# A change to a kernel

A Trainium2 kernel in raw Bass. Each change is traced through the code before it is run; then its result is given, and at the end why.

## The inputs

From the reference program:

~~~python
kernel_name = 'mk_gnn_resnorm_d2_gnn_r64_6d0bc6'
~~~

The reference program's inputs, by name, type and shape:

~~~text
x: float32 [100000, 64]
src: int32 [25000]
dst: int32 [25000]
edge_attr_32: float32 [25000, 32]
edge_weight: float32 [25000]
edge_weight_n2: float32 [25000]
L0_gnn_W: float32 [64, 64]
L0_gnn_b: float32 [64]
L0_gnn_deg_coeff: float32 [2]
L0_gnn_coeff_param: float32 [3]
L0_gnn_scale_param: float32 [1]
L1_gnn_We1: float32 [64, 160]
L1_gnn_be1: float32 [64]
L1_gnn_We2: float32 [64, 64]
L1_gnn_be2: float32 [64]
L1_gnn_Wn1: float32 [64, 128]
L1_gnn_bn1: float32 [64]
L1_gnn_Wn2: float32 [64, 64]
L1_gnn_bn2: float32 [64]
~~~

## The kernel

This version passes the check below. Parts that the changes do not touch are left out, as marked.

~~~python
import concourse.bass as bass
from concourse import mybir
from contextlib import ExitStack
F32 = mybir.dt.float32
I32 = mybir.dt.int32
ALU = mybir.AluOpType
ACT = mybir.ActivationFunctionType
AXX = mybir.AxisListType.X
class Chain:
    def __init__(self, eng, sem):
        self.eng, self.sem, self.n, self.passed = eng, sem, 0, 0
    def mark(self, ins):
        ins.then_inc(self.sem, 1)
        self.n += 1
        return self.n
    def need(self, n):
        self.eng.wait_ge(self.sem, self.passed + n)
        self.eng.nop(nofuse=True)
    def step(self, ins):
        self.need(self.mark(ins))
def wait(eng, sem, value):
    if isinstance(value, int) and value <= 0:
        return
    eng.wait_ge(sem, value)
    eng.nop(nofuse=True)
LAG = 5
def over_groups(eng, groups, body, chain=None, per_pass=0):
    pairs = (groups - LAG) // 2
    assert LAG + 2 * pairs == groups
    for i in range(LAG):
        body(i, i % 2, i // 2)
    n = chain.n if chain else 0
    with eng.Fori(0, pairs) as k:
        if chain:
            chain.passed = k * per_pass
        body(k * 2 + LAG, LAG % 2, k + LAG // 2)
        body(k * 2 + LAG + 1, (LAG + 1) % 2, k + (LAG + 1) // 2)
    if chain:
        assert chain.n - n == per_pass, chain.n - n
        chain.n, chain.passed = n + pairs * per_pass, 0
    for i in range(groups, groups + LAG):
        body(i, i % 2, i // 2)
def gnn(nc, x, src, dst, edge_attr, edge_w, edge_w2, W, b, deg_coeff, coeff_param, scale_param,
        We1, be1, We2, be2, Wn1, bn1, Wn2, bn2, out):
    N, F = x.shape
    E, EF = edge_attr.shape
    P = 128
    T = -(-E // P)
    G = 4
    GROUPS = T // G
    assert T == GROUPS * G
    FULL = E // T
    REST = E - FULL * T
    assert FULL == P - 1
    TRASH = N
    R = 8
    CH = P * R
    HALF = GROUPS
    B_STEP = -(-(N - CH - HALF * CH) // (HALF - 1))
    B0 = N - CH - (HALF - 1) * B_STEP
    assert B0 <= HALF * CH and B_STEP <= CH
    EPS_LN, EPS_SIM = 1e-5, 1e-8
    ZR = -(-(N + P) // (GROUPS * P)) * P
    sums = nc.dram_tensor("prop_sums", [GROUPS * ZR, F], F32, kind="Internal").ap()
    aggs = nc.dram_tensor("message_sums", [GROUPS * ZR, F], F32, kind="Internal").ap()
    src_rows = nc.dram_tensor("src_rows", [1 + T, P], F32, kind="Internal").ap()
    ctx = ExitStack()
    with ctx:
        def sb(name, shape, dt=F32):
            return ctx.enter_context(nc.sbuf_tensor(name, shape, dt))
        def ps(name):
            return ctx.enter_context(nc.psum_tensor(name, [P, 512], F32))
        def sem(name):
            return ctx.enter_context(nc.semaphore(name))
        ident = sb("ident", [P, P])
        lower = sb("lower", [P, P])
        ones = sb("ones", [1, P])
        no_src = sb("no_src", [1, P])
        lane = sb("lane", [P, 1])
        wt = sb("wt", [P, 9, P])
        w2x = sb("w2x", [P, F])
        wmean = sb("wmean", [P, 1])
        w2c = sb("w2c", [P, F])
        w2z = sb("w2z", [P, F])
        wh_w = sb("wh_w", [P, P])
        wc_w = sb("wc_w", [P, F])
        z_w = sb("z_w", [P, P])
        n2_w = sb("n2_w", [P, P])
        brow = sb("brow", [P, F])
        brow_c = sb("brow_c", [P, F])
        zrow = sb("zrow", [P, F])
        be2_row = sb("be2_row", [P, F])
        bn2_row = sb("bn2_row", [P, F])
        bn2_c = sb("bn2_c", [P, F])
        zrow8 = sb("zrow8", [1, R, F])
        n2row8 = sb("n2row8", [1, R, F])
        rmean = sb("rmean", [P, 3])
        be1_col = sb("be1_col", [F, 1])
        bn1_col = sb("bn1_col", [P, 1])
        par = sb("par", [P, 6])
        pe_ = sb("par_e", [P, 8])
        cs = sb("cs", [P, 3])
        src_i = sb("src_i", [P, T], I32)
        dst_i = sb("dst_i", [P, T], I32)
        src_f = sb("src_f", [P, T])
        dst_f = sb("dst_f", [P, T])
        base = sb("base", [P, T])
        ew = sb("ew", [P, T])
        ew2 = sb("ew2", [P, T])
        tmp_a = sb("tmp_a", [P, T])
        tmp_b = sb("tmp_b", [P, T])
        gat_idx = sb("gat_idx", [P, T + 2 * G, 2], I32)
        off_trash = sb("off_trash", [P, T])
        sct_idx = sb("sct_idx", [P, T], I32)
        ef = sb("ef", [P, T, EF])
        srct = sb("srct", [P, 2, P])
        y_all = sb("y_all", [P, T, 2 * F])
        stage = y_all[:, 0:9, :]
        gi = [sb(f"gi{q}", [P, G, 2], I32) for q in range(2)]
        si = [sb(f"si{q}", [P, G], I32) for q in range(2)]
        xg = [sb(f"xg{q}", [P, G, 2 * F]) for q in range(2)]
        xt = sb("xt", [P, G * P])
        efg = sb("efg", [P, P])
        eft = sb("eft", [P, P])
        ht = sb("ht", [F, G * P])
        srcb = sb("srcb", [P, G, P])
        same = [sb(f"same{q}", [P, G, P]) for q in range(2)]
        before = sb("before", [P, G, P])
# ... lines 129 to 141 left out
        NE = 2 * G
# ... lines 143 to 155 left out
        zero = sb("zero", [P, ZR // P * F])
# ... lines 157 to 160 left out
        sums_zero = sem("sums_zero"); aggs_zero = sem("aggs_zero"); ef_in = sem("ef_in")
        wt_ps = sem("wt_ps"); wt_set = sem("wt_set"); weights_set = sem("weights_set")
        srct_ps = sem("srct_ps"); srct_set = sem("srct_set"); src_rows_out = sem("src_rows_out")
        exps = sem("exps"); exp_in = sem("exp_in"); idx_set = sem("idx_set"); src_f_set = sem("src_f_set")
# ... lines 165 to 170 left out
        a_gi = sem("a_gi"); a_xg = [sem("a_xg0"), sem("a_xg1")]
# ... lines 172 to 185 left out
        def min_int(a, b):
            return min(a, b) if isinstance(a, int) else a
        def live(i):
            return not isinstance(i, int) or 0 <= i < GROUPS
        def grp(i):
            return bass.ds(i * G, G)
        def per_edge(a):
            return a[0:FULL * T].rearrange("(p t) -> p t", t=T), a[FULL * T:E].rearrange("(a t) -> a t", a=1)
        def row(a, n=P):
            return a.rearrange("(a f) -> a f", a=1).to_broadcast([n, a.shape[0]])
        N_EDGE = 8
        N_WEIGHT = 22
        block = ctx.enter_context(nc.Block())
        @block.sync
        def _(sp):
            sp.wait_ge(pads_set, 1)
            for a, t in ((src, src_i), (dst, dst_i), (edge_w, ew), (edge_w2, ew2)):
                whole, rest = per_edge(a)
                sp.dma_start(t[0:FULL, :], whole).then_inc(edges_in, 16)
                sp.dma_start(t[FULL:P, 0:REST], rest).then_inc(edges_in, 16)
            sp.dma_start(par[:, 0:3], row(coeff_param)).then_inc(params_in, 16)
            sp.dma_start(par[:, 3:4], row(scale_param)).then_inc(params_in, 16)
            sp.dma_start(par[:, 4:6], row(deg_coeff)).then_inc(params_in, 16)
            loads = [(w2x[0:F, :], W), (w2x[F:P, :], W), (stage[0:F, 0, :], We1[:, 0:P])]
            loads += [(stage[0:F, 1 + j, EF * j:EF * (j + 1)], We1[:, P:P + EF]) for j in range(G)]
            loads += [(stage[0:F, 5, 0:F], We2), (stage[0:F, 6, :], Wn1),
                      (stage[0:F, 7, 0:F], Wn1[:, 0:F]), (stage[F:P, 7, F:P], Wn1[:, 0:F]),
                      (stage[0:F, 8, 0:F], Wn2), (stage[F:P, 8, F:P], Wn2),
                      (brow[:, :], row(b)), (be2_row[:, :], row(be2)), (bn2_row[:, :], row(bn2)),
                      (be1_col[:, :], be1.rearrange("(f a) -> f a", a=1)),
                      (bn1_col[0:F, :], bn1.rearrange("(f a) -> f a", a=1)),
                      (bn1_col[F:P, :], bn1.rearrange("(f a) -> f a", a=1))]
            sp.wait_ge(zero_set, 2)
            for to, of in loads:
                sp.dma_start(to, of).then_inc(weights_in, 16)
            assert len(loads) == N_WEIGHT - 3
            sp.dma_start(sums.rearrange("(c p r) f -> p c (r f)", p=P, c=GROUPS),
                         zero[:, :].unsqueeze(1).to_broadcast([P, GROUPS, ZR // P * F])).then_inc(sums_zero, 16)
            sp.dma_start(ef[0:FULL, :, :], edge_attr[0:FULL * T, :].rearrange("(p t) f -> p t f", t=T)).then_inc(ef_in, 16)
            sp.dma_start(ef[FULL:P, 0:REST, :], edge_attr[FULL * T:E, :].rearrange("(a t) f -> a t f", a=1)).then_inc(ef_in, 16)
            sp.wait_ge(srct_set, 1)
            sp.dma_start(src_rows[0:1, :], no_src[:, :]).then_inc(src_rows_out, 16)
            sp.dma_start(src_rows[1:1 + P, :], srct[:, 0, :]).then_inc(src_rows_out, 16)
            sp.dma_start(src_rows[1 + P:1 + T, :], srct[0:T - P, 1, :]).then_inc(src_rows_out, 16)
            sp.wait_ge(src_rows_out, 48)
            def chunk(a, r0):
                return a[bass.ds(r0, CH), :].rearrange("(p r) f -> p (r f)", r=R)
            def load_srcb(row0, sem_in):
                sp.dma_start(srcb[:, :, :].rearrange("p g e -> p (g e)"),
                             src_rows[bass.ds(row0, G), :].rearrange("(a g) e -> a (g e)", a=1)
                             .to_broadcast([P, G * P])).then_inc(sem_in, 16)
            def load_chunk(i, d0, row_of):
                if live(i):
                    wait(sp, xd_t, i + d0)
                    sp.dma_start(xd[:, :], chunk(x, row_of(i))).then_inc(xd_in, 16)
            def store_chunk(i, d0, row_of):
                if live(i - 5):
                    wait(sp, od_set, i - 5 + d0 + 1)
                    wait(sp, od_out, (i - 5 + d0) * 16)
                    sp.dma_start(chunk(out, row_of(i - 5)), od[:, :]).then_inc(od_out, 16)
            def body_a(i, q, h):
                load_chunk(i, 0, lambda n: n * CH)
                if live(i - 1):
                    wait(sp, a_same, i - 1)
                    load_srcb((i - 1) * G + 1, a_srcb)
                store_chunk(i, 0, lambda n: n * CH)
                if live(i):
                    sp.dma_start(aggs[bass.ds(i * ZR, ZR), :].rearrange("(p r) f -> p (r f)", p=P), zero[:, :])\
                      .then_inc(aggs_zero, 16)
            def body_b(i, q, h):
                load_chunk(i, HALF, lambda n: n * B_STEP + B0)
                if live(i - 2):
                    wait(sp, b_same, i - 2)
                    load_srcb((i - 2) * G + 1, b_srcb)
                store_chunk(i, HALF, lambda n: n * B_STEP + B0)
            def body_c(i, q, h):
                if live(i):
                    wait(sp, c_eq, i)
                    load_srcb(i * G, c_srcb)
# ... lines 265 to 269 left out
            sp.wait_ge(od_out, 16 * 2 * HALF)
        @block.gpsimd
        def _(pool):
            ch = Chain(pool, pool_chain)
            ch.step(nc.gpsimd.memset(ident[:, :], 0.0))
            ch.step(nc.gpsimd.affine_select(out=ident[:, :], in_=ident[:, :], compare_op=ALU.not_equal, fill=1.0,
                                            base=0, pattern=[[-1, P]], channel_multiplier=1))
            ch.step(nc.gpsimd.memset(lower[:, :], 1.0))
            ch.step(nc.gpsimd.affine_select(out=lower[:, :], in_=lower[:, :], compare_op=ALU.is_gt, fill=0.0,
                                            base=0, pattern=[[-1, P]], channel_multiplier=1))
            ch.step(nc.gpsimd.iota(lane[:, :], pattern=[[0, 1]], base=N, channel_multiplier=1,
                                   allow_small_or_imprecise_dtypes=True))
            ch.step(nc.gpsimd.memset(no_src[:, :], -1.0))
            nc.gpsimd.memset(ones[:, :], 1.0).then_inc(consts_set, 1)
            def gather(to, table, index, done):
                nc.gpsimd.indirect_dma_start(to, None, table, bass.IndirectOffsetOnAxis(ap=index, axis=0))\
                    .then_inc(done, 16)
            def add(table, q, j, tile, acc):
                wait(pool, acc, tile * 16)
                nc.gpsimd.indirect_dma_start(table, bass.IndirectOffsetOnAxis(ap=si[q][:, j:j + 1], axis=0),
                                             sm[q][:, j, :], None, compute_op=ALU.add).then_inc(acc, 16)
            def gather_both(table, q, j, done):
                gather(xg[q][:, j, 0:F], table, gi[q][:, j, 0:1], done[q])
                gather(xg[q][:, j, F:2 * F], table, gi[q][:, j, 1:2], done[q])
            def body_a(i, q, h):
                if live(i):
                    wait(pool, a_gi, i + 1)
                    wait(pool, a_xt_ps, i - 1)
                if live(i - 5):
                    wait(pool, a_sum, i - 5 + 1)
                for j in range(G):
                    if live(i):
                        gather_both(x, q, j, a_xg)
                    if live(i - 5):
                        add(sums, 1 - q, j, (i - 5) * G + j, a_acc)
                if isinstance(i, int) and i == 4:
                    pool.wait_ge(sums_zero, 16)
            over_groups(pool, GROUPS, body_a)
            pool.wait_ge(a_acc, 16 * T)
            def body_b(i, q, h):
                if live(i):
                    wait(pool, b_gi, i + 1)
                    wait(pool, b_v, i - 1)
                if live(i - 5):
                    wait(pool, b_sum, i - 5 + 1)
                for j in range(G):
                    if live(i):
                        gather_both(sums, q, j, b_pg)
                    if live(i - 5):
                        add(aggs, 1 - q, j, (i - 5) * G + j, b_acc)
                if isinstance(i, int) and i == 4:
                    pool.wait_ge(aggs_zero, 16 * GROUPS)
            over_groups(pool, GROUPS, body_b)
            pool.wait_ge(b_acc, 16 * T)
            def body_c(i, q, h):
                if live(i):
                    wait(pool, c_gi, i + 1)
                    wait(pool, c_xt_ps, i - 1)
                if live(i - 3):
                    wait(pool, c_out, i - 3 + 1)
                    wait(pool, c_idx, i - 3 + 1)
                for j in range(G):
                    if live(i):
                        gather(xg[q][:, j, F:2 * F], aggs, gi[q][:, j, 0:1], c_ag[q])
                    if live(i - 3):
                        wait(pool, c_sct[j % 2], ((i - 3) * (G // 2) + j // 2) * 16)
                        nc.gpsimd.indirect_dma_start(out, bass.IndirectOffsetOnAxis(ap=si[1 - q][:, j:j + 1], axis=0),
                                                     sm[1 - q][:, j, :], None, bounds_check=N - 1, oob_is_err=False)\
                            .then_inc(c_sct[j % 2], 16)
                if isinstance(i, int) and i == 2:
                    pool.wait_ge(od_out, 16 * 2 * HALF)
            over_groups(pool, GROUPS, body_c)
            for done in c_sct:
                pool.wait_ge(done, 16 * T // 2)
        @block.tensor
        def _(pe):
            mm, tr = nc.tensor.matmul, nc.tensor.transpose
            pe.wait_ge(consts_set, 1)
            pe.wait_ge(src_f_set, 1)
            tr(p_t[:, 0:P], src_f[:, 0:P], ident[:, :])
            tr(p_t[0:T - P, P:2 * P], src_f[:, P:T], ident[:, :]).then_inc(srct_ps, 1)
            pe.wait_ge(weights_in, 16 * (N_WEIGHT - 3))
            for k in range(9):
                last = tr((p_w, p_z, p_s)[k // 4][:, (k % 4) * P:(k % 4 + 1) * P], stage[:, k, :], ident[:, :])
            last.then_inc(wt_ps, 1)
            pe.wait_ge(weights_set, 2)
            def dense_in(d):
                wait(pe, xd_in, d * 16 + 16)
                wait(pe, xdt_set, d)
                for k in range(4):
                    last = tr(p_d[:, k * P:(k + 1) * P], xd[:, k * P:(k + 1) * P], ident[:, :])
                last.then_inc(xd_t, 1)
            def with_row(p, left, right, biases):
                for k in range(4):
                    s = slice(k * P, (k + 1) * P)
                    mm(p[:, s], left[:, s], right, start=True, stop=False)
                    last = mm(p[:, s], ones[:, :], biases[:, 2 * k:2 * k + 2, :].rearrange("a r f -> a (r f)"),
                              start=False, stop=True)
                return last
            def dense_z(d):
                wait(pe, xdt_set, d + 1)
                wait(pe, x1d_set, d)
                with_row(p_e, xdt, z_w[:, :], zrow8).then_inc(zd_ps, 1)
            def dense_t(d, q):
                wait(pe, x1d_set, d + 1)
                wait(pe, x1t_set, d)
                for k in range(4):
                    last = tr(p_x[:, k * P:(k + 1) * P], x1d[q][:, k * P:(k + 1) * P], ident[:, :])
                last.then_inc(x1d_t, 1)
            def dense_h(d):
                wait(pe, x1t_set, d + 1)
                mm(p_t[:, :], wt[:, 7, :], x1t[:, :], start=True, stop=True).then_inc(hd_ps, 1)
            def dense_o(d):
                wait(pe, hd_set, d + 1)
                wait(pe, vd_set, d)
                with_row(p_o, hd, n2_w[:, :], n2row8).then_inc(od_ps, 1)
            def group_sum(p, q, done):
                for j in range(G):
                    last = mm(p[:, j * F:(j + 1) * F], same[q][:, j, :], msg[:, j, :], start=True, stop=True)
                last.then_inc(done, 1)
            def body_a(i, q, h):
                d = i - 3
                if live(i):
# ... lines 393 to 395 left out
                    for j in range(G):
                        last = tr(p_t[:, j * P:(j + 1) * P], xg[q][:, j, :], ident[:, :])
                    last.then_inc(a_xt_ps, 1)
                if live(d):
                    wait(pe, a_sum, i - 3)
# ... lines 401 to 409 left out
                if live(i):
# ... lines 411 to 413 left out
                    for j in range(G):
# ... lines 415 to 417 left out
                        last = mm(p_s[:, j * F:(j + 1) * F], lhs, wc_w[:, :], start=True, stop=True)
                    last.then_inc(a_wh_ps, 1)
                if live(i - 1):
                    dense_z(i - 1)
                if live(d):
                    dense_o(d)
            def body_b(i, q, h):
                g, d = i - 2, i - 3 + HALF
                if live(g):
                    wait(pe, b_x1, g + 1)
                    wait(pe, hd_set, d)
                    for j in range(G):
                        tr(p_t[:, j * P:(j + 1) * P], x1e[:, j, :], ident[:, :])
                    wait(pe, b_ef, g + 1)
                    wait(pe, x1t_set, min_int(d, 2 * HALF))
                    tr(p_x[:, 0:P], efg[:, :], ident[:, :]).then_inc(b_xt_ps, 1)
                if live(i):
                    dense_in(i + HALF)
                if live(i - 3):
                    wait(pe, b_xt, min_int(g + 1, GROUPS))
                    dense_t(d, 1 - q)
                if live(g):
                    wait(pe, b_xt, g + 1)
                    wait(pe, b_h, g)
                    for j in range(G):
                        s = slice(j * P, (j + 1) * P)
                        mm(p_w[0:F, s], wt[:, 0, 0:F], xt[:, s], start=True, stop=False)
                        last = mm(p_w[0:F, s], wt[:, 1 + j, 0:F], eft[:, :], start=False, stop=True)
                    last.then_inc(b_h_ps, 1)
                if live(i - 3):
                    dense_h(d)
                if live(i - 1):
                    dense_z(i - 1 + HALF)
                if live(g):
                    wait(pe, b_h, g + 1)
                    wait(pe, b_m0, g)
                    for j in range(G):
                        last = mm(p_z[:, j * F:(j + 1) * F], ht[:, j * P:(j + 1) * P], wt[0:F, 5, 0:F],
                                  start=True, stop=True)
                    last.then_inc(b_m_ps, 1)
                if live(i - 3):
                    dense_o(d)
                    wait(pe, b_m, i - 3 + 1)
                    wait(pe, b_same, i - 3 + 1)
                    wait(pe, b_sum, i - 3)
                    group_sum(p_s, 1 - q, b_sum_ps)
            def body_c(i, q, h):
                if live(i):
# ... lines 466 to 468 left out
                    for j in range(G):
                        last = tr(p_t[:, j * P:(j + 1) * P], xg[q][:, j, :], ident[:, :])
                    last.then_inc(c_xt_ps, 1)
                    wait(pe, c_xt, i + 1)
                    wait(pe, c_h, i)
                    mm(p_w[0:F, :], wt[:, 6, 0:F], xt[:, :], start=True, stop=True).then_inc(c_h_ps, 1)
                    wait(pe, c_h, i + 1)
                    wait(pe, c_v, i)
                    for j in range(G):
                        last = mm(p_z[:, j * F:(j + 1) * F], ht[:, j * P:(j + 1) * P], n2_w[0:F, 0:F],
                                  start=True, stop=True)
                    last.then_inc(c_o_ps, 1)
            over_groups(pe, GROUPS, body_a)
            over_groups(pe, GROUPS, body_b)
            over_groups(pe, GROUPS, body_c)
        @block.scalar
        def _(act):
            A = nc.scalar.activation
            act.wait_ge(exp_in, 1)
            A(pe_[:, 0:4], pe_[:, 0:4], ACT.Exp)
            A(tmp_a[:, :], tmp_a[:, :], ACT.Exp).then_inc(exps, 1)
            act.wait_ge(exps, 1)
            A(pe_[:, 3:4], pe_[:, 3:4], ACT.Ln, bias=1.0)
            A(tmp_a[:, :], tmp_a[:, :], ACT.Ln, bias=1.0).then_inc(exps, 1)
            act.wait_ge(srct_ps, 1)
            nc.scalar.copy(srct[:, 0, :], p_t[:, 0:P])
            nc.scalar.copy(srct[0:T - P, 1, :], p_t[0:T - P, P:2 * P]).then_inc(srct_set, 1)
            act.wait_ge(wt_ps, 1)
            nc.scalar.copy(wt[:, 0:4, :].rearrange("p k f -> p (k f)"), p_w[:, :])
            nc.scalar.copy(wt[:, 4:8, :].rearrange("p k f -> p (k f)"), p_z[:, :])
            nc.scalar.copy(wt[:, 8, :], p_s[:, 0:P]).then_inc(wt_set, 1)
            act.wait_ge(wt_set, 1)
            nc.scalar.copy(ht[0:1, 0:1], be1_col[0:1, :]).then_inc(weights_set, 1)
            A(xt[0:1, 0:1], be1_col[0:1, :], ACT.Silu)
            def copy_gi(i, q, done):
                nc.scalar.copy(gi[q][:, :, :], gat_idx[:, grp(i), :]).then_inc(done, 1)
            def dense_xt(d):
                wait(act, xd_t, d + 1)
                wait(act, zd_ps, d)
                nc.scalar.copy(xdt[:, :], p_d[:, :]).then_inc(xdt_set, 1)
            def dense_sq(d):
                wait(act, zd_ps, d + 1)
                wait(act, var1_set, d)
                A(sqd[:, :], p_e[:, :], ACT.Square).then_inc(sqd_set, 1)
            def dense_x1t(d):
                wait(act, x1d_t, d + 1)
                wait(act, hd_ps, d)
                nc.scalar.copy(x1t[:, :], p_x[:, :]).then_inc(x1t_set, 1)
            def dense_silu(d):
                wait(act, hd_ps, d + 1)
                wait(act, od_ps, d)
                A(hd[:, :], p_t[:, :], ACT.Silu, bias=bn1_col[:, :]).then_inc(hd_set, 1)
            def dense_sqv(d):
                wait(act, vd_set, d + 1)
                wait(act, var2_set, d)
                A(sqv[:, :], vd[:, :], ACT.Square).then_inc(sqv_set, 1)
            def keep_sum(p, g, q, sum_ps, acc, done):
                wait(act, sum_ps, g + 1)
                wait(act, acc, (g - 1) * (16 * G))
                nc.scalar.copy(si[q][:, :], sct_idx[:, grp(g)])
                nc.scalar.copy(sm[q][:, :, :].rearrange("p g f -> p (g f)"), p[:, 0:G * F]).then_inc(done, 1)
            def body_a(i, q, h):
                if live(i):
                    wait(act, a_xt_ps, i + 1)
                    wait(act, a_wh_ps, i)
                    nc.scalar.copy(xt[:, :], p_t[:, :]).then_inc(a_xt, 1)
                    copy_gi(i + 2, q, a_gi)
                if live(i - 3):
# ... lines 537 to 551 left out
            def body_b(i, q, h):
                g = i - 2
                if live(i - 1):
                    wait(act, b_xt_ps, i - 1)
                    nc.scalar.copy(efg[:, :], ef[:, grp(i - 1), :].rearrange("p g f -> p (g f)")).then_inc(b_ef, 1)
                if live(g):
                    wait(act, b_xt_ps, g + 1)
                    wait(act, b_h_ps, g)
                    nc.scalar.copy(xt[:, :], p_t[:, :])
                    nc.scalar.copy(eft[:, :], p_x[:, 0:P]).then_inc(b_xt, 1)
                    nc.scalar.copy(y_all[:, grp(g), 0:F], x1e[:, :, 0:F]).then_inc(b_keep, 1)
                if live(i - 3):
                    dense_x1t(i - 3 + HALF)
                    wait(act, b_m0, i - 3 + 1)
                    wait(act, b_sum_ps, i - 3)
                    A(msg[:, :, :], prod[:, :, :], ACT.Silu).then_inc(b_m, 1)
                if live(g):
                    wait(act, b_h_ps, g + 1)
                    wait(act, b_m_ps, g)
                    A(ht[:, :], p_w[0:F, :], ACT.Silu, bias=be1_col[:, :]).then_inc(b_h, 1)
                if live(i - 3):
                    dense_silu(i - 3 + HALF)
                if live(i - 4):
                    dense_sqv(i - 4 + HALF)
                if live(i):
                    wait(act, b_v, i + 1)
                    wait(act, b_var, i)
                    A(sq[:, :, :], wh[:, :, :], ACT.Square).then_inc(b_sq, 1)
                    copy_gi(i + 2, q, b_gi)
                if live(i - 1):
                    dense_sq(i - 1 + HALF)
                if live(i):
                    dense_xt(i + HALF)
                if live(i - 3):
                    keep_sum(p_s, i - 3, 1 - q, b_sum_ps, b_acc, b_sum)
            def body_c(i, q, h):
                if live(i):
                    wait(act, c_xt_ps, i - 1)
                    nc.scalar.copy(xg[q][:, :, 0:F], y_all[:, grp(i), 0:F]).then_inc(c_x1, 1)
                if live(i - 1):
                    wait(act, c_v, i)
                    wait(act, c_var, i - 1)
                    A(sq[:, :, 0:F], wh[:, :, 0:F], ACT.Square).then_inc(c_sq, 1)
                if live(i):
                    wait(act, c_xt_ps, i + 1)
                    wait(act, c_h_ps, i)
                    nc.scalar.copy(xt[:, :], p_t[:, :]).then_inc(c_xt, 1)
                    wait(act, c_h_ps, i + 1)
                    wait(act, c_o_ps, i)
                    A(ht[:, :], p_w[0:F, :], ACT.Silu, bias=bn1_col[0:F, :]).then_inc(c_h, 1)
                    copy_gi(i + 2, q, c_gi)
            def first_gi(done):
                copy_gi(0, 0, done)
                copy_gi(1, 1, done)
            act.wait_ge(idx_set, 1)
            first_gi(a_gi)
            over_groups(act, GROUPS, body_a)
            act.wait_ge(a_acc, 16 * T)
            first_gi(b_gi)
            over_groups(act, GROUPS, body_b)
            act.wait_ge(b_acc, 16 * T)
            first_gi(c_gi)
            over_groups(act, GROUPS, body_c)
        @block.vector
        def _(dve):
            V = nc.vector
            TT, TS, STT = V.tensor_tensor, V.tensor_scalar, V.scalar_tensor_tensor
            V.memset(src_i[96:P, :], N + P - 1)
            V.memset(dst_i[96:P, :], 0)
            V.memset(ew[96:P, :], 0.0)
            V.memset(ew2[96:P, :], 0.0).then_inc(pads_set, 1)
            V.memset(ef[96:P, :, :], 0.0).then_inc(zero_set, 1)
            V.memset(zero[:, :], 0.0)
            V.memset(stage, 0.0).then_inc(zero_set, 1)
            ch = Chain(dve, dve_chain)
            ch.step(V.memset(wh_w[:, :], 0.0))
            ch.step(V.memset(z_w[:, :], 0.0))
            ch.step(V.memset(wc_w[:, :], 0.0))
            ch.step(V.memset(n2_w[:, :], 0.0))
            dve.wait_ge(consts_set, 1)
            dve.wait_ge(edges_in, 16 * N_EDGE)
            V.tensor_copy(src_f[:, :], src_i[:, :]).then_inc(src_f_set, 1)
            dve.wait_ge(src_f_set, 1)
            ch.step(V.tensor_copy(dst_f[:, :], dst_i[:, :]))
            V.memset(gat_idx[:, T:T + 2 * G, :], 0)
            TS(gat_idx[:, 0:T, 0], src_f[:, :], float(N - 1), None, ALU.min)
            TS(gat_idx[:, 0:T, 1], dst_f[:, :], float(N - 1), None, ALU.min).then_inc(idx_set, 1)
            ch.step(TS(off_trash[:, :], src_f[:, :], lane[:, :], None, ALU.subtract))
            dve.wait_ge(params_in, 48)
            ch.step(TS(ew2[:, :], ew2[:, :], par[:, 4:5], par[:, 5:6], ALU.mult, ALU.add))
            ch.step(TS(tmp_b[:, :], ew2[:, :], -1.0, None, ALU.mult))
            ch.step(TT(tmp_a[:, :], ew2[:, :], tmp_b[:, :], ALU.min))
            ch.step(V.tensor_reduce(pe_[:, 4:5], par[:, 0:3], AXX, ALU.max))
            ch.step(TS(pe_[:, 0:3], par[:, 0:3], pe_[:, 4:5], None, ALU.subtract))
            ch.step(TS(pe_[:, 5:6], par[:, 3:4], -1.0, None, ALU.mult))
            TT(pe_[:, 3:4], pe_[:, 5:6], par[:, 3:4], ALU.min).then_inc(exp_in, 1)
            dve.wait_ge(exps, 2)
            ch.step(STT(tmp_b[:, :], ew2[:, :], 0.0, tmp_a[:, :], ALU.max, ALU.add))
            ch.step(TT(base[:, :], tmp_b[:, :], ew[:, :], ALU.mult))
            ch.step(TT(tmp_b[:, :], src_f[:, :], dst_f[:, :], ALU.not_equal))
            ch.step(TT(base[:, :], base[:, :], tmp_b[:, :], ALU.mult))
            ch.step(STT(pe_[:, 6:7], par[:, 3:4], 0.0, pe_[:, 3:4], ALU.max, ALU.add))
            ch.step(V.tensor_reduce(pe_[:, 5:6], pe_[:, 0:3], AXX, ALU.add))
            ch.step(V.reciprocal(pe_[:, 7:8], pe_[:, 5:6]))
            ch.step(TS(cs[:, :], pe_[:, 0:3], pe_[:, 7:8], pe_[:, 6:7], ALU.mult, ALU.mult))
            dve.wait_ge(weights_in, 16 * (N_WEIGHT - 3))
            def centre(to, of, mean):
                ch.step(V.tensor_reduce(mean, of, AXX, ALU.add))
                ch.step(TS(mean, mean, 1.0 / F, None, ALU.mult))
                ch.step(TS(to, of, mean, None, ALU.subtract))
            centre(w2c[:, :], w2x[:, :], wmean[:, :])
            centre(brow_c[:, :], brow[:, :], rmean[:, 0:1])
            centre(bn2_c[:, :], bn2_row[:, :], rmean[:, 1:2])
            ch.step(TS(zrow[:, :], brow_c[:, :], cs[:, 2:3], None, ALU.mult))
            for r in range(R):
                V.tensor_copy(zrow8[:, r, :], zrow[0:1, :])
                ch.step(V.tensor_copy(n2row8[:, r, :], bn2_c[0:1, :]))
            ch.step(TT(w2z[:, :], ident[:, 0:F], ident[:, F:P], ALU.add))
            ch.step(TS(w2z[:, :], w2z[:, :], -1.0 / F, None, ALU.add))
            ch.step(STT(w2z[:, :], w2c[:, :], cs[:, 2:3], w2z[:, :], ALU.mult, ALU.add))
            for lo, hi in ((0, F), (F, P)):
                V.tensor_copy(wh_w[lo:hi, lo:hi], w2x[lo:hi, :])
                ch.step(V.tensor_copy(z_w[lo:hi, lo:hi], w2z[lo:hi, :]))
            ch.step(V.tensor_copy(wc_w[F:P, :], w2c[F:P, :]))
            dve.wait_ge(wt_set, 1)
            for lo, hi in ((0, F), (F, P)):
                centre(n2_w[lo:hi, lo:hi], wt[lo:hi, 8, lo:hi], rmean[lo:hi, 2:3])
            V.tensor_copy(rmean[:, 2:3], rmean[:, 1:2]).then_inc(weights_set, 1)
            dve.wait_ge(weights_set, 2)
            dve.wait_ge(ef_in, 32)
            def r8(a):
                return a[:, :].rearrange("p (r f) -> p r f", f=F)
            V1, V2 = slice(NE, NE + R), slice(NE + R, NE + 2 * R)
            def bc(a, n):
                return a.unsqueeze(2).to_broadcast([P, a.shape[1], n])
            def rsqrt_step(ch, k):
                if k:
                    ch.need(ch.root)
                y, v, w = ry[:, :], rv[:, :], rw[:, :]
# ... lines 691 to 696 left out
                elif k % 3 == 0:
                    ins = STT(w, w, -0.5, v, ALU.mult, ALU.mult)
                else:
                    ins = STT(y, w, 1.5, y, ALU.add, ALU.mult)
                ch.root = ch.mark(ins)
            ROOT_STEPS = 11
            def dense_x1(d, q):
                wait(dve, vd_set, d - 1)
                TT(r8(x1d[q]), r8(p_e), bc(ry[:, V1], F), ALU.mult).then_inc(x1d_set, 1)
            def dense_out(d):
                wait(dve, od_out, d * 16)
                TT(r8(od), r8(vd), bc(ry[:, V2], F), ALU.mult).then_inc(od_set, 1)
            def dense_v(d, q):
                wait(dve, od_ps, d + 1)
                wait(dve, od_set, d)
                TT(vd[:, :], p_o[:, :], x1d[q][:, :], ALU.add).then_inc(vd_set, 1)
            def dense_var1(d):
                wait(dve, sqd_set, d + 1)
                V.tensor_reduce(raw[:, V1], r8(sqd), AXX, ALU.add).then_inc(var1_set, 1)
            def dense_var2(d):
                wait(dve, sqv_set, d + 1)
                V.tensor_reduce(raw[:, V2], r8(sqv), AXX, ALU.add).then_inc(var2_set, 1)
            def same_src(i, q, srcb_in, done):
                wait(dve, srcb_in, i * 16 + 16)
                TT(same[q][:, :, :], srcb[:, :, :], src_f[:, grp(i)].unsqueeze(2).to_broadcast([P, G, P]),
                   ALU.is_equal).then_inc(done, 1)
            def halves(a):
                return a[:, :, :].rearrange("p g (h f) -> p (g h) f", f=F)
            def variances(ch, cols):
                return ch.mark(TS(rv[:, cols], raw[:, cols], 1.0 / F, EPS_LN, ALU.mult, ALU.add))
# ... lines 727 to 729 left out
            def body_a(i, q, h):
                roots = live(i - 2) or live(i - 5)
                new, old = live(i - 1), live(i - 2)
                def root(k):
                    if roots:
                        rsqrt_step(ch, k)
# ... lines 736 to 744 left out
                if new:
                    wait(dve, a_wh_ps, i)
                    wait(dve, a_sq, i - 1)
                    TT(halves(wh), r8(p_w), brow[:, :].unsqueeze(1).to_broadcast([P, R, F]), ALU.add).then_inc(a_wh, 1)
                root(2)
                if old:
# ... lines 751 to 758 left out
                if new:
                    TT(y_all[:, grp(i - 1), :].rearrange("p g (h f) -> p (g h) f", f=F), r8(p_z),
                       zrow[:, :].unsqueeze(1).to_broadcast([P, R, F]), ALU.add).then_inc(a_y, 1)
                root(5)
                if old:
# ... lines 764 to 784 left out
                if old:
                    ch.need(t)
                    TS(sct_idx[:, grp(i - 2)], cnt[:, :], lane[:, :], None, ALU.add).then_inc(a_idx, 1)
                root(10)
                if roots:
# ... lines 790 to 824 left out
            def body_b(i, q, h):
                roots = live(i - 1) or live(i - 5)
                def root(k):
                    if roots:
                        rsqrt_step(ch, k)
                if roots:
                    wait(dve, b_var, min_int(i, GROUPS))
                    wait(dve, var1_set, min_int(i - 1, GROUPS) + HALF)
                    wait(dve, var2_set, i - 4 + HALF)
                    ch.need(variances(ch, slice(0, NE + 2 * R)))
                root(0)
                if live(i - 3):
                    wait(dve, b_sum_ps, i - 4)
                    same_src(i - 3, 1 - q, b_srcb, b_same)
                root(1)
                if live(i - 3):
                    wait(dve, b_m_ps, i - 3 + 1)
                    wait(dve, b_m, i - 3)
                    TT(prod[:, :, :], p_z[:, 0:G * F].rearrange("p (g f) -> p g f", f=F),
                       be2_row[:, :].unsqueeze(1).to_broadcast([P, G, F]), ALU.add).then_inc(b_m0, 1)
                for k in range(2, ROOT_STEPS):
                    root(k)
                if roots:
                    ch.need(ch.root)
                if live(i - 1):
                    wait(dve, b_keep, i - 1)
                    wait(dve, b_xt_ps, i - 1)
                    TT(halves(x1e), halves(wh), bc(ry[:, 0:NE], F), ALU.mult).then_inc(b_x1, 1)
                if live(i - 5):
                    dense_out(i - 5 + HALF)
                if live(i - 4):
                    dense_v(i - 4 + HALF, q)
                if live(i - 2):
                    dense_x1(i - 2 + HALF, q)
                if live(i):
                    wait(dve, b_pg[q], (h + 1) * (32 * G))
                    wait(dve, b_x1, i)
                    TT(wh[:, :, :], y_all[:, grp(i), :], xg[q][:, :, :], ALU.add).then_inc(b_v, 1)
                if live(i - 4):
                    dense_var2(i - 4 + HALF)
                if live(i):
                    wait(dve, b_sq, i + 1)
                    V.tensor_reduce(raw[:, 0:NE], halves(sq), AXX, ALU.add).then_inc(b_var, 1)
                if live(i - 1):
                    dense_var1(i - 1 + HALF)
# ... lines 870 to 872 left out
            def body_c(i, q, h):
                if live(i - 1):
                    wait(dve, c_o_ps, i)
                    ch.step(TT(prod[:, :, :], p_z[:, 0:G * F].rearrange("p (g f) -> p g f", f=F),
                               bn2_c[:, :].unsqueeze(1).to_broadcast([P, G, F]), ALU.add))
                    TT(wh[:, :, 0:F], prod[:, :, :], y_all[:, grp(i - 1), 0:F], ALU.add).then_inc(c_v, 1)
                    wait(dve, c_srcb, i * 16)
                    TT(same[0][:, :, :], srcb[:, :, :], src_f[:, grp(i - 1)].unsqueeze(2).to_broadcast([P, G, P]),
# ... lines 881 to 892 left out
                    for done in c_sct:
                        wait(dve, done, (i - 2) * (8 * G))
                    TT(si[1 - q][:, :], cnt[:, :], sct_idx[:, grp(i - 1)], ALU.max).then_inc(c_idx, 1)
                    for k in range(3, ROOT_STEPS):
                        rsqrt_step(ch, k)
# ... lines 898 to 900 left out
_INS = ['x', 'src', 'dst', 'edge_attr_32', 'edge_weight', 'edge_weight_n2', 'L0_gnn_W', 'L0_gnn_b',
        'L0_gnn_deg_coeff', 'L0_gnn_coeff_param', 'L0_gnn_scale_param', 'L1_gnn_We1', 'L1_gnn_be1', 'L1_gnn_We2',
        'L1_gnn_be2', 'L1_gnn_Wn1', 'L1_gnn_bn1', 'L1_gnn_Wn2', 'L1_gnn_bn2']
_OUTS = [((100000, 64), 'float32')]
A_STEPS, B_STEPS, C_STEPS = 52, 24, 30
def kernel(**inputs):
# ... lines 907 to 912 left out
    for name in _INS:
        a = _np.ascontiguousarray(inputs[name])
        arrays[f"in_{name}_dram"] = a
        args.append(nc.dram_tensor(f"in_{name}_dram", a.shape, _mybir.dt.from_np(a.dtype), kind="ExternalInput").ap())
    for i, (shape, dtype) in enumerate(_OUTS):
        dt = _mybir.dt.from_np(_np.dtype(dtype))
        args.append(nc.dram_tensor(f"out_{i}_dram", shape, dt, kind="ExternalOutput").ap())
# ... lines 920 to 923 left out
~~~

## The check

Each version is built for the chip and then run in the instruction-level simulator with its race detector on. The run must end, and the outputs must be finite and agree with the reference within bounds. A version can fail by a data race, a semaphore race, a deadlock, NaN or inf, wrong values, a read of memory that it has not written, or a refusal by the build. The simulator fills memory that was never written with NaN and refuses most reads of bytes that still belong to an earlier tile.

## Change 1, to the kernel above

~~~diff
--- before.py
+++ after.py
@@ -3,6 +3,7 @@
 from contextlib import ExitStack
 F32 = mybir.dt.float32
 I32 = mybir.dt.int32
+BF16 = mybir.dt.bfloat16
 ALU = mybir.AluOpType
 ACT = mybir.ActivationFunctionType
 AXX = mybir.AxisListType.X
@@ -74,7 +75,6 @@
             return ctx.enter_context(nc.semaphore(name))
         ident = sb("ident", [P, P])
         lower = sb("lower", [P, P])
-        ones = sb("ones", [1, P])
         no_src = sb("no_src", [1, P])
         lane = sb("lane", [P, 1])
         wt = sb("wt", [P, 9, P])
@@ -92,8 +92,14 @@
         be2_row = sb("be2_row", [P, F])
         bn2_row = sb("bn2_row", [P, F])
         bn2_c = sb("bn2_c", [P, F])
-        zrow8 = sb("zrow8", [1, R, F])
-        n2row8 = sb("n2row8", [1, R, F])
+        PARTS = (0, 32, 64)
+        ones_b = sb("ones_b", [65, P], BF16)
+        zrow8 = sb("zrow8", [65, R, F], BF16)
+        n2row8 = sb("n2row8", [65, R, F], BF16)
+        part_b = sb("part_b", [P, F], BF16)
+        part = sb("part", [P, F])
+        left_z = sb("left_z", [P, F])
+        left_n = sb("left_n", [P, F])
         rmean = sb("rmean", [P, 3])
         be1_col = sb("be1_col", [F, 1])
         bn1_col = sb("bn1_col", [P, 1])
@@ -216,13 +222,18 @@
                       (bn1_col[0:F, :], bn1.rearrange("(f a) -> f a", a=1)),
                       (bn1_col[F:P, :], bn1.rearrange("(f a) -> f a", a=1))]
             sp.wait_ge(zero_set, 2)
-            for to, of in loads:
+            zeroed = []
+            def zero_sums(pieces):
+                for _ in range(min(pieces, GROUPS - len(zeroed))):
+                    c = len(zeroed)
+                    sp.dma_start(sums[c * ZR:(c + 1) * ZR, :].rearrange("(p r) f -> p (r f)", p=P), zero[:, :])\
+                        .then_inc(sums_zero, 16)
+                    zeroed.append(c)
+            for k, (to, of) in enumerate(loads):
                 sp.dma_start(to, of).then_inc(weights_in, 16)
+                if k % 3 == 0:
+                    zero_sums(1)
             assert len(loads) == N_WEIGHT - 3
-            sp.dma_start(sums.rearrange("(c p r) f -> p c (r f)", p=P, c=GROUPS),
-                         zero[:, :].unsqueeze(1).to_broadcast([P, GROUPS, ZR // P * F])).then_inc(sums_zero, 16)
-            sp.dma_start(ef[0:FULL, :, :], edge_attr[0:FULL * T, :].rearrange("(p t) f -> p t f", t=T)).then_inc(ef_in, 16)
-            sp.dma_start(ef[FULL:P, 0:REST, :], edge_attr[FULL * T:E, :].rearrange("(a t) f -> a t f", a=1)).then_inc(ef_in, 16)
             sp.wait_ge(srct_set, 1)
             sp.dma_start(src_rows[0:1, :], no_src[:, :]).then_inc(src_rows_out, 16)
             sp.dma_start(src_rows[1:1 + P, :], srct[:, 0, :]).then_inc(src_rows_out, 16)
@@ -249,9 +260,19 @@
                     wait(sp, a_same, i - 1)
                     load_srcb((i - 1) * G + 1, a_srcb)
                 store_chunk(i, 0, lambda n: n * CH)
-                if live(i):
-                    sp.dma_start(aggs[bass.ds(i * ZR, ZR), :].rearrange("(p r) f -> p (r f)", p=P), zero[:, :])\
+                if isinstance(i, int) and i < LAG:
+                    zero_sums(9)
+                else:
+                    sp.dma_start(aggs[bass.ds((i - LAG) * ZR, ZR), :].rearrange("(p r) f -> p (r f)", p=P), zero[:, :])\
                       .then_inc(aggs_zero, 16)
+                if isinstance(i, int) and i == LAG - 1:
+                    assert len(zeroed) == GROUPS
+                if isinstance(i, int) and i == GROUPS:
+                    sp.wait_ge(zero_set, 3)
+                    sp.dma_start(ef[0:FULL, :, :], edge_attr[0:FULL * T, :].rearrange("(p t) f -> p t f", t=T))\
+                      .then_inc(ef_in, 16)
+                    sp.dma_start(ef[FULL:P, 0:REST, :], edge_attr[FULL * T:E, :].rearrange("(a t) f -> a t f", a=1))\
+                      .then_inc(ef_in, 16)
             def body_b(i, q, h):
                 load_chunk(i, HALF, lambda n: n * B_STEP + B0)
                 if live(i - 2):
@@ -279,8 +300,7 @@
                                             base=0, pattern=[[-1, P]], channel_multiplier=1))
             ch.step(nc.gpsimd.iota(lane[:, :], pattern=[[0, 1]], base=N, channel_multiplier=1,
                                    allow_small_or_imprecise_dtypes=True))
-            ch.step(nc.gpsimd.memset(no_src[:, :], -1.0))
-            nc.gpsimd.memset(ones[:, :], 1.0).then_inc(consts_set, 1)
+            nc.gpsimd.memset(no_src[:, :], -1.0).then_inc(consts_set, 1)
             def gather(to, table, index, done):
                 nc.gpsimd.indirect_dma_start(to, None, table, bass.IndirectOffsetOnAxis(ap=index, axis=0))\
                     .then_inc(done, 16)
@@ -303,7 +323,7 @@
                     if live(i - 5):
                         add(sums, 1 - q, j, (i - 5) * G + j, a_acc)
                 if isinstance(i, int) and i == 4:
-                    pool.wait_ge(sums_zero, 16)
+                    pool.wait_ge(sums_zero, 16 * GROUPS)
             over_groups(pool, GROUPS, body_a)
             pool.wait_ge(a_acc, 16 * T)
             def body_b(i, q, h):
@@ -360,11 +380,10 @@
                     last = tr(p_d[:, k * P:(k + 1) * P], xd[:, k * P:(k + 1) * P], ident[:, :])
                 last.then_inc(xd_t, 1)
             def with_row(p, left, right, biases):
+                mm(p[:, :], ones_b[:, :], biases[:, :, :].rearrange("a r f -> a (r f)"), start=True, stop=False)
                 for k in range(4):
                     s = slice(k * P, (k + 1) * P)
-                    mm(p[:, s], left[:, s], right, start=True, stop=False)
-                    last = mm(p[:, s], ones[:, :], biases[:, 2 * k:2 * k + 2, :].rearrange("a r f -> a (r f)"),
-                              start=False, stop=True)
+                    last = mm(p[:, s], left[:, s], right, start=False, stop=True)
                 return last
             def dense_z(d):
                 wait(pe, xdt_set, d + 1)
@@ -484,6 +503,13 @@
         @block.scalar
         def _(act):
             A = nc.scalar.activation
+            def copy_gi(i, q, done):
+                nc.scalar.copy(gi[q][:, :, :], gat_idx[:, grp(i), :]).then_inc(done, 1)
+            def first_gi(done):
+                copy_gi(0, 0, done)
+                copy_gi(1, 1, done)
+            act.wait_ge(idx_set, 1)
+            first_gi(a_gi)
             act.wait_ge(exp_in, 1)
             A(pe_[:, 0:4], pe_[:, 0:4], ACT.Exp)
             A(tmp_a[:, :], tmp_a[:, :], ACT.Exp).then_inc(exps, 1)
@@ -500,8 +526,6 @@
             act.wait_ge(wt_set, 1)
             nc.scalar.copy(ht[0:1, 0:1], be1_col[0:1, :]).then_inc(weights_set, 1)
             A(xt[0:1, 0:1], be1_col[0:1, :], ACT.Silu)
-            def copy_gi(i, q, done):
-                nc.scalar.copy(gi[q][:, :, :], gat_idx[:, grp(i), :]).then_inc(done, 1)
             def dense_xt(d):
                 wait(act, xd_t, d + 1)
                 wait(act, zd_ps, d)
@@ -600,13 +624,9 @@
                     wait(act, c_o_ps, i)
                     A(ht[:, :], p_w[0:F, :], ACT.Silu, bias=bn1_col[0:F, :]).then_inc(c_h, 1)
                     copy_gi(i + 2, q, c_gi)
-            def first_gi(done):
-                copy_gi(0, 0, done)
-                copy_gi(1, 1, done)
-            act.wait_ge(idx_set, 1)
-            first_gi(a_gi)
             over_groups(act, GROUPS, body_a)
             act.wait_ge(a_acc, 16 * T)
+            act.wait_ge(ef_in, 32)
             first_gi(b_gi)
             over_groups(act, GROUPS, body_b)
             act.wait_ge(b_acc, 16 * T)
@@ -620,14 +640,16 @@
             V.memset(dst_i[96:P, :], 0)
             V.memset(ew[96:P, :], 0.0)
             V.memset(ew2[96:P, :], 0.0).then_inc(pads_set, 1)
-            V.memset(ef[96:P, :, :], 0.0).then_inc(zero_set, 1)
-            V.memset(zero[:, :], 0.0)
+            V.memset(zero[:, :], 0.0).then_inc(zero_set, 1)
             V.memset(stage, 0.0).then_inc(zero_set, 1)
             ch = Chain(dve, dve_chain)
             ch.step(V.memset(wh_w[:, :], 0.0))
             ch.step(V.memset(z_w[:, :], 0.0))
             ch.step(V.memset(wc_w[:, :], 0.0))
             ch.step(V.memset(n2_w[:, :], 0.0))
+            V.memset(ones_b[:, :], 1.0)
+            V.memset(zrow8[:, :, :], 0.0)
+            ch.step(V.memset(n2row8[:, :, :], 0.0))
             dve.wait_ge(consts_set, 1)
             dve.wait_ge(edges_in, 16 * N_EDGE)
             V.tensor_copy(src_f[:, :], src_i[:, :]).then_inc(src_f_set, 1)
@@ -663,9 +685,15 @@
             centre(brow_c[:, :], brow[:, :], rmean[:, 0:1])
             centre(bn2_c[:, :], bn2_row[:, :], rmean[:, 1:2])
             ch.step(TS(zrow[:, :], brow_c[:, :], cs[:, 2:3], None, ALU.mult))
-            for r in range(R):
-                V.tensor_copy(zrow8[:, r, :], zrow[0:1, :])
-                ch.step(V.tensor_copy(n2row8[:, r, :], bn2_c[0:1, :]))
+            for k, p0 in enumerate(PARTS):
+                for to, left in ((zrow8, left_z if k else zrow), (n2row8, left_n if k else bn2_c)):
+                    ch.step(V.tensor_copy(to[p0:p0 + 1, :, :],
+                                          left[p0:p0 + 1, :].unsqueeze(1).to_broadcast([1, R, F])))
+                    if k < 2:
+                        rest = left_z if to is zrow8 else left_n
+                        ch.step(V.tensor_copy(part_b[:, :], left[:, :]))
+                        ch.step(V.tensor_copy(part[:, :], part_b[:, :]))
+                        ch.step(TT(rest[:, :], left[:, :], part[:, :], ALU.subtract))
             ch.step(TT(w2z[:, :], ident[:, 0:F], ident[:, F:P], ALU.add))
             ch.step(TS(w2z[:, :], w2z[:, :], -1.0 / F, None, ALU.add))
             ch.step(STT(w2z[:, :], w2c[:, :], cs[:, 2:3], w2z[:, :], ALU.mult, ALU.add))
@@ -678,7 +706,7 @@
                 centre(n2_w[lo:hi, lo:hi], wt[lo:hi, 8, lo:hi], rmean[lo:hi, 2:3])
             V.tensor_copy(rmean[:, 2:3], rmean[:, 1:2]).then_inc(weights_set, 1)
             dve.wait_ge(weights_set, 2)
-            dve.wait_ge(ef_in, 32)
+            V.memset(ef[96:P, REST:T, :], 0.0).then_inc(zero_set, 1)
             def r8(a):
                 return a[:, :].rearrange("p (r f) -> p r f", f=F)
             V1, V2 = slice(NE, NE + R), slice(NE + R, NE + 2 * R)
~~~

### Trace

1. The diff, hunk by hunk.
   - Adds the name `BF16`.
   - Drops `ones`.
   - `zrow8` and `n2row8` become bf16 `[65, R, F]`. Adds `ones_b`, `part_b`, `part`, `left_z`, `left_n`.
   - SP: the single `sums` zeroing becomes one DMA per group. The `ef` loads leave the prologue.
   - SP `body_a`: zeroes `sums` in trips 0 to 4, `aggs` from trip 5, and loads `ef` at `i == GROUPS` behind `zero_set` 3.
   - Pool: `consts_set` now rides on the `no_src` memset, and the `sums_zero` wait becomes `16 * GROUPS`.
   - PE `with_row`: one bf16 bias matmul over the whole bank, then four fp32 matmuls.
   - ACT: `copy_gi` and `first_gi(a_gi)` move to the front; `ef_in` is awaited before `body_b`.
   - DVE: the `zero_set` increments are rearranged, new memsets and the three-part split are added, a partial `ef` memset replaces the `ef_in` wait.

2. Sizes. `out` has 100000 rows, so `B0 <= HALF * CH` and `B_STEP <= CH` with CH = 1024 give GROUPS of at least 49. `LAG + 2 * pairs == groups` makes it odd. The edge count is 25000, so GROUPS is 49. Does `assert len(zeroed) == GROUPS` hold? The 19 loads give k = 0, 3, ..., 18, which is 7 pieces; five trips of 9 give 45, so capacity is 52. That covers 49 and 51. Chunking for 49 is the tight fit to N (2 × 49 × 1024 = 100352), which the design with HALF = GROUPS suggests. At 49 the trips issue 9, 9, 9, 9 and 6, and `min(pieces, GROUPS - len(zeroed))` stops there. The counting closes for those sizes; 53 or more would trip the assert, and nothing printed points to it.

3. Slices of `sums`: piece c covers rows c·ZR to (c+1)·ZR, and ZR is a multiple of 128, so `"(p r) f -> p (r f)"` has shape `[128, ZR/128·F]`, that of `zero`. `sums_zero` reaches 16·GROUPS only when every piece has landed. The Trainium skill's DMA page warns that shared semaphores mislead at intermediate values; Pool waits for the total, so the first `add(sums, ...)`, in trip 5, is covered.

4. Can Pool's wait at the end of trip 4 hang, since the last pieces are issued in SP's trip 4? SP there waits `xd_t >= 4`, and `a_same >= 3` in order to load group 3. Gathers 0 to 4 are issued before Pool blocks. ACT's `keep_sum` needs `acc` at (g−1)·64, which is 0 for g = 1; only g = 2, which the lag of 3 seen in PE puts at trip 5, needs an add. SP's trip 4 stores nothing, as `live(-1)` is false. The exact places of `dense_in` and `same_src` in `body_a` are partly left out; `dense_z(i - 1)` and `old = live(i - 2)` are consistent with progress using gathers through 4. No printed cycle appears.

5. `aggs`: trips 5 to GROUPS+4 take the else branch, symbolic ones included because `isinstance` is false. The index `i - LAG` runs 0 to GROUPS−1: trip 5 zeroes chunk 0, a middle trip 29 zeroes 24, trip 53 (at 49) zeroes 48. The total is 16·GROUPS, the value awaited in Pool `body_b` at i = 4, before its first add. Every chunk is written once.

6. `zero_set`: DVE increments with `zero`, then `stage`, then `ef`. SP's wait for 2 therefore covers both `zero` and `stage`. The third increment follows `weights_set` 2, which needs the loads behind SP's wait for 2; SP waits for 3 only at trip GROUPS. There is no circular wait, and one engine makes the increments in sequence.

7. `ef` bytes: who writes row 127, columns REST to T? `V.memset(ef[96:P, REST:T, :], 0.0)` does. `E // T == 127` forces REST < T, so that slice is not empty. Rows 96 to 126 in those columns are then overwritten by DMA, ordered through `zero_set` 3. Row 127, columns 0 to REST, comes from the second DMA. The printed reader is ACT's `efg` copy in `body_b`; ACT now has `act.wait_ge(ef_in, 32)` itself, so the removed DVE wait is replaced on the reading engine. The memset reaches ACT through SP and the DMA as well.

8. Early `first_gi`: `idx_set` is raised by the second `TS` into `gat_idx`, after the first and the pad memset on DVE. That needs only edges and constants, both issued before SP's loads wait. Gathers may start sooner, but `xg` has no prologue user in the printed lines, and `gi` reuse still starts in `body_a` after `a_xt_ps`. `exp_in` comes later from DVE without needing ACT first. Closed.

9. `consts_set`: every earlier Pool constant is drained by `ch.step`, and `no_src` itself carries the increment. SP reads `no_src` after `srct_set`, which follows PE's wait on `consts_set`. Printed users of `ones` are gone; PE lines in `body_a` are partly left out.

10. Bias split. `zrow` and `bn2_c` have equal values on all 128 rows, as `brow`, `bn2_row` and `cs` come from row broadcasts. For k = 0 the bf16 head goes to row 0, and `rest = left - float(bf16(left))`. For k = 1 the head of that residue goes to row 32, and the subtraction works in place, element on element, in `left_z` or `left_n`. For k = 2 the last residue goes to row 64. Each instruction is a `ch.step`, including across the reuse of `part_b`. Partition starts are 0, 32, 64, and the TT inputs start in one quadrant. Three bf16 parts carry about 24 bits, so the precision is near fp32.

11. Could other rows of the 65 hold garbage? Memsets put zero in all of `zrow8` and `n2row8`, ones in `ones_b`; the step on `n2row8` follows the other two in DVE order. DVE's later `weights_set` increment precedes PE's use. Zero times one adds nothing.

12. `with_row`: K = 65, M = 128, output 512 fp32, one bank, both operands bf16 in SBUF. The PSUM page of the Trainium skill says `first_mm` clears the whole bank and later matmuls add where bits are set. The bias matmul writes all 512 columns first, so by these bits each fp32 slice adds to its bias; no later start clears a sibling slice. PE writes land in issue order, and `last` is the last issued. Guards such as `x1d_set` still precede the first write. In `body_b`, ACT runs `dense_sq(i - 1)` before `dense_xt(i)`, so `xdt_set` also covers its read of `p_e`.

13. Space per partition: −512 for `ones`, −2048 for the two narrower rows, +256 +128 +256 +512 for the new tensors; it shrinks by 1408 bytes.

14. Weighing: no fault was met. The riskiest new accesses are ACT's read of `ef`, closed by `act.wait_ge(ef_in, 32)` behind `sp.wait_ge(zero_set, 3)`, and the shared-bank accumulation, which has a single start over all 512 columns. Residual doubt lies in the hidden `body_a` lines. The forecast is a pass.

Verdict before the run: it passes the check (chance of passing: 88 in 100).

### Result

The version failed with a data race.

~~~text
RaceCondition: Single-core race (core 0)
WRITE(xt) without proper synchronization with prior op WRITE(xt) which is Activation instruction #13, but this WRITE is only synchronized with Activation instructions through #12.
Prior Instruction I-3003 : ACT Activation out=[dt.float32@xt_set:[[512, 1], [1, 1]]] in=[dt.float32@be1_col_set:[[1, 1], [1, 1]], 0, 1, 0] func=ActivationFunctionType.Silu 
Current Instruction I-3006 : ACT TensorCopy out=[dt.float32@xt_set:[[512, 128], [1, 512]]] in=[dt.float32@p_t_set:[[512, 128], [1, 512]]]  update:S[a_xt]++1
~~~

## Why change 1 failed

Another version passed the same check. Against the failing version:

~~~diff
--- before.py
+++ after.py
@@ -105,6 +105,7 @@
         bn1_col = sb("bn1_col", [P, 1])
         par = sb("par", [P, 6])
         pe_ = sb("par_e", [P, 8])
+        warm = sb("warm", [1, 1])
         cs = sb("cs", [P, 3])
         src_i = sb("src_i", [P, T], I32)
         dst_i = sb("dst_i", [P, T], I32)
@@ -372,7 +373,8 @@
             for k in range(9):
                 last = tr((p_w, p_z, p_s)[k // 4][:, (k % 4) * P:(k % 4 + 1) * P], stage[:, k, :], ident[:, :])
             last.then_inc(wt_ps, 1)
-            pe.wait_ge(weights_set, 2)
+            pe.wait_ge(weights_set, 1)
+            pe.wait_ge(wt_set, 1)
             def dense_in(d):
                 wait(pe, xd_in, d * 16 + 16)
                 wait(pe, xdt_set, d)
@@ -383,7 +385,7 @@
                 mm(p[:, :], ones_b[:, :], biases[:, :, :].rearrange("a r f -> a (r f)"), start=True, stop=False)
                 for k in range(4):
                     s = slice(k * P, (k + 1) * P)
-                    last = mm(p[:, s], left[:, s], right, start=False, stop=True)
+                    last = mm(p[:, s], left[:, s], right, start=False, stop=k == 3)
                 return last
             def dense_z(d):
                 wait(pe, xdt_set, d + 1)
@@ -516,6 +518,8 @@
             act.wait_ge(exps, 1)
             A(pe_[:, 3:4], pe_[:, 3:4], ACT.Ln, bias=1.0)
             A(tmp_a[:, :], tmp_a[:, :], ACT.Ln, bias=1.0).then_inc(exps, 1)
+            act.wait_ge(exps, 2)
+            A(warm[:, :], pe_[0:1, 3:4], ACT.Silu)
             act.wait_ge(srct_ps, 1)
             nc.scalar.copy(srct[:, 0, :], p_t[:, 0:P])
             nc.scalar.copy(srct[0:T - P, 1, :], p_t[0:T - P, P:2 * P]).then_inc(srct_set, 1)
@@ -523,9 +527,6 @@
             nc.scalar.copy(wt[:, 0:4, :].rearrange("p k f -> p (k f)"), p_w[:, :])
             nc.scalar.copy(wt[:, 4:8, :].rearrange("p k f -> p (k f)"), p_z[:, :])
             nc.scalar.copy(wt[:, 8, :], p_s[:, 0:P]).then_inc(wt_set, 1)
-            act.wait_ge(wt_set, 1)
-            nc.scalar.copy(ht[0:1, 0:1], be1_col[0:1, :]).then_inc(weights_set, 1)
-            A(xt[0:1, 0:1], be1_col[0:1, :], ACT.Silu)
             def dense_xt(d):
                 wait(act, xd_t, d + 1)
                 wait(act, zd_ps, d)
@@ -705,7 +706,7 @@
             for lo, hi in ((0, F), (F, P)):
                 centre(n2_w[lo:hi, lo:hi], wt[lo:hi, 8, lo:hi], rmean[lo:hi, 2:3])
             V.tensor_copy(rmean[:, 2:3], rmean[:, 1:2]).then_inc(weights_set, 1)
-            dve.wait_ge(weights_set, 2)
+            dve.wait_ge(weights_set, 1)
             V.memset(ef[96:P, REST:T, :], 0.0).then_inc(zero_set, 1)
             def r8(a):
                 return a[:, :].rearrange("p (r f) -> p r f", f=F)
~~~

The message names the pair. Instruction #13 on ACT is the warm-up `A(xt[0:1, 0:1], be1_col[0:1, :], ACT.Silu)`, which raises no semaphore. The later write is `body_a`'s `nc.scalar.copy(xt[:, :], p_t[:, :])`.

Counting ACT engine instructions: two `copy_gi`, two Exp, two Ln, two `srct` copies, three `wt` copies, then the `ht` copy as #12. That copy raises `weights_set`, for which PE waits, so `a_xt_ps` reaches ACT's copy with ACT known through #12 only.

Before the change, `first_gi(a_gi)` followed the Silu. Pool's `wait(pool, a_gi, i + 1)` led through gathers and transposes to `a_xt_ps`, which thus covered the Silu (the PE wait on the gathers is likely among left-out lines). Moving `first_gi` ahead cut that path. The deciding rule comes from the message: on ACT even same-engine writes to the same bytes need a completion path.

The repair deletes the warm-up writes to `ht` and `xt`, and runs Silu into the unread `warm` after `act.wait_ge(exps, 2)`. Since #12's increment goes too, `weights_set` waits drop to 1 and PE waits on `wt_set`. It also sets `stop=k == 3` in `with_row`, a line that does not touch `xt`. Deleting the write to `xt` removes the overlap, a cure rather than silencing.

Chip harm is unclear and not run: ScalarE is strict FIFO.

The trace in hindsight. Step 8 went wrong. It examined the moved `first_gi`, said "but `xg` has no prologue user in the printed lines, and `gi` reuse still starts in `body_a` after `a_xt_ps`", and ended with "Closed". Of the earlier `a_gi` it tested only what that lets start sooner. It assumed without checking that nothing relied on `a_gi` coming late, as a completion signal for the ACT instructions issued before it.

The printed code shows the loss: after the move the unmarked Silu into `xt` stands last in ACT's prologue, with no increment behind it before `wait(act, a_xt_ps, i + 1)` and the copy into all of `xt`. The nearest increment, on the `ht` copy, precedes the Silu.

Step 14 named the `ef` read and the bank accumulation as riskiest and never mentioned `xt`. The counts in steps 2, 5 and 13 hold on recount.

To carry over. When an instruction carrying a semaphore increment moves earlier on its engine, list the unmarked writes it used to follow, and check that each still has a completion path to the next write of the same bytes, even on the same engine.
